# Semaphore credits for the hidden-row stores and the odd expert-row stores, with the waits renumbered to match

A Trainium2 kernel in raw Bass, reviewed for correctness before it was run.

## The reference

~~~python
import numpy as np
import jax
import jax.numpy as jnp
def _softmax(x, axis=-1):
    return jax.nn.softmax(x, axis=axis)
def _gelu(x):
    return jax.nn.gelu(x, approximate=True)
def _silu(x):
    return jax.nn.silu(x)
def _sigmoid(x):
    return jax.nn.sigmoid(x)
def _layernorm(x, axis=-1, eps=1e-05):
    m = jnp.mean(x, axis=axis, keepdims=True)
    v = jnp.var(x, axis=axis, keepdims=True)
    return (x - m) / jnp.sqrt(v + eps)
def _scatter_add(tgt, idx, src, axis=0):
    return tgt.at[idx].add(src)
def _segment_sum(src, seg, n):
    return jax.ops.segment_sum(src, seg, n)
kernel_name = 'mk_adaln_ffn_d1_seqx_r4_c89a0a'
def setup_inputs(seed: int=0):
    np.random.seed(seed)
    _w = jnp.asarray
    def _rec_inputs():
        import jax
        import jax.numpy as jnp
        _rk = jax.random.key(seed)
        x = 7.22e-05 + 1 * jax.random.normal(jax.random.fold_in(_rk, 1), (16, 256, 512), jnp.float32)
        _lenS = 256 - jax.random.randint(jax.random.fold_in(_rk, 7), (16,), 0, max(1, 256 // 4) + 1, jnp.int32)
        _lenS2 = 256 - jax.random.randint(jax.random.fold_in(_rk, 8), (16,), 0, max(1, 256 // 4) + 1, jnp.int32)
        cond_2048 = jax.random.bernoulli(jax.random.fold_in(_rk, 11), 0.5063, (16, 512)).astype(jnp.float32)
        return (x, cond_2048)
    x, cond_2048 = _rec_inputs()
    def _L0_cond_setup():
        import jax, jax.numpy as jnp
        import numpy as np
        NH = 8
        NEG = -1e+30
        key = jax.random.key(seed)
        k1, k2, k3, k4 = jax.random.split(key, 4)
        B, D, T = (4, 256, 512)
        x = jax.random.normal(k1, (B, D, T), dtype=jnp.float32)
        mask = jax.random.randint(k2, (B, T), 0, 2).astype(jnp.float32)
        lim = float(np.sqrt(6.0 / (D + D)))
        Wq = jax.random.uniform(k3, (D, D), dtype=jnp.float32, minval=-lim, maxval=lim)
        Wo = jax.random.uniform(k4, (D, D), dtype=jnp.float32, minval=-lim, maxval=lim)
        return {'x': x, 'mask': mask, 'Wq': Wq, 'Wo': Wo}
    _L0_cond_all = _L0_cond_setup()
    _L0_cond_in = {k: v for k, v in _L0_cond_all.items() if k in ('Wq', 'Wo')}
    del _L0_cond_all
    def _L0_ffn_setup():
        import jax, jax.numpy as jnp
        import numpy as np
        B, S, D, I, E, K = (4, 256, 512, 256, 8, 2)
        key = jax.random.key(seed)
        ks = jax.random.split(key, 7)
        def w(k, shape, fan_in):
            return jax.random.normal(k, shape, dtype=jnp.float32) * fan_in ** (-0.5)
        return {'hidden_states': jax.random.normal(ks[0], (B, S, D), dtype=jnp.float32), 'router_w': w(ks[1], (D, E), D), 'gate_up_w': w(ks[2], (E, D, 2 * I), D), 'down_w': w(ks[3], (E, I, D), I), 'shared_gate_w': w(ks[4], (D, I), D), 'shared_up_w': w(ks[5], (D, I), D), 'shared_down_w': w(ks[6], (I, D), I)}
    _L0_ffn_all = _L0_ffn_setup()
    _L0_ffn_in = {k: v for k, v in _L0_ffn_all.items() if k in ('router_w', 'gate_up_w', 'down_w', 'shared_gate_w', 'shared_up_w', 'shared_down_w')}
    del _L0_ffn_all
    return {'x': x, 'cond_2048': cond_2048, 'L0_cond_Wq': _L0_cond_in['Wq'], 'L0_cond_Wo': _L0_cond_in['Wo'], 'L0_ffn_router_w': _L0_ffn_in['router_w'], 'L0_ffn_gate_up_w': _L0_ffn_in['gate_up_w'], 'L0_ffn_down_w': _L0_ffn_in['down_w'], 'L0_ffn_shared_gate_w': _L0_ffn_in['shared_gate_w'], 'L0_ffn_shared_up_w': _L0_ffn_in['shared_up_w'], 'L0_ffn_shared_down_w': _L0_ffn_in['shared_down_w']}
def reference(x, cond_2048, L0_cond_Wq, L0_cond_Wo, L0_ffn_router_w, L0_ffn_gate_up_w, L0_ffn_down_w, L0_ffn_shared_gate_w, L0_ffn_shared_up_w, L0_ffn_shared_down_w):
    import jax
    import jax.numpy as jnp
    def _L0_cond_ref(x, mask, Wq, Wo):
        import jax, jax.numpy as jnp
        import numpy as np
        NH = 8
        NEG = -1e+30
        B, D, T = x.shape
        dk = D // NH
        scale = 1.0 / jnp.sqrt(jnp.asarray(dk, x.dtype))
        xt = jnp.transpose(x, (0, 2, 1))
        q = xt @ Wq.T
        qh = q.reshape(B, T, NH, dk).transpose(0, 2, 1, 3)
        scores = scale * jnp.einsum('bhqd,bhkd->bhqk', qh, qh)
        cmask = mask[:, None, None, :]
        rmask = mask[:, None, :, None]
        logits = (scores * cmask + (1.0 - cmask) * NEG) * rmask
        attn = jax.nn.softmax(logits, axis=-1)
        ctx = jnp.einsum('bhqk,bhkd->bhqd', attn, qh)
        ctx = ctx.transpose(0, 2, 1, 3).reshape(B, T, D)
        out = ctx @ Wo.T
        return jnp.transpose(out, (0, 2, 1))
    def _L0_ffn_ref(hidden_states, router_w, gate_up_w, down_w, shared_gate_w, shared_up_w, shared_down_w):
        import jax, jax.numpy as jnp
        import numpy as np
        B, S, D, I, E, K = (4, 256, 512, 256, 8, 2)
        Bb, Ss, Dd = hidden_states.shape
        x = hidden_states.reshape(-1, Dd)
        T = x.shape[0]
        shared = jax.nn.silu(x @ shared_gate_w) * (x @ shared_up_w) @ shared_down_w
        logits = x @ router_w
        top_val, top_idx = jax.lax.top_k(logits, K)
        probs = jnp.zeros_like(logits).at[jnp.arange(T)[:, None], top_idx].set(jax.nn.sigmoid(top_val))
        xin = probs.T[:, :, None] * x[None]
        gu = jnp.einsum('etd,edf->etf', xin, gate_up_w)
        gate, up = jnp.split(gu, 2, axis=-1)
        h = jax.nn.silu(gate) * up
        expert_out = jnp.einsum('eti,eid->etd', h, down_w)
        combined = shared + expert_out.sum(axis=0)
        return combined.reshape(Bb, Ss, Dd)
    x = x + _L0_ffn_ref(_L0_cond_ref(x, cond_2048, L0_cond_Wq, L0_cond_Wo), L0_ffn_router_w, L0_ffn_gate_up_w, L0_ffn_down_w, L0_ffn_shared_gate_w, L0_ffn_shared_up_w, L0_ffn_shared_down_w)
    return x
_drawn_inputs = setup_inputs
def setup_inputs(seed=0):
    import zlib
    import numpy as np
    out = dict(_drawn_inputs(seed))
    spreads = {}
    factors = {}
    for name, (base, spread) in spreads.items():
        noise = np.random.default_rng([zlib.crc32(name.encode()), seed]).standard_normal(out[name].shape)
        drawn = base * np.exp(spread * noise) if base else spread * noise
        out[name] = jnp.asarray(drawn.astype(out[name].dtype))
    for name, factor in factors.items():
        out[name] = (out[name] * factor).astype(out[name].dtype)
    return out
~~~

## The kernel before

This version passed the check below.

Parts that the change does not touch are left out, as marked.

~~~python
from contextlib import ExitStack
import concourse.bass as bass
from concourse import mybir
ALU = mybir.AluOpType
ACT = mybir.ActivationFunctionType
AX = mybir.AxisListType
F32 = mybir.dt.float32
I32 = mybir.dt.int32
P = 128
BANK = 512
DK = 32
HEADS_AT_ONCE = P // DK
NEG = -1e30
LOWEST = -3.0e38
FIRST, MIDDLE, LAST = range(3)
MISC = [("q1", 0, "A"), ("prev_recip1", 1, "B"), ("v1", 2, "A"), ("prev_hid0", 3, "A"), ("prev_hid1", 3, "B"),
        ("next_q0", 4, "A"), ("prev_hidT0", 4, "B"), ("prev_hidT1", 5, "A"), ("recip0", 5, "B"),
        ("next_v0", 6, "A"), ("prev_router", 6, "B")]
MISC_SETUP = 5
def misc_list(kind):
    return [m for m in MISC
            if not (kind == FIRST and m[0].startswith("prev")) and not (kind == LAST and m[0].startswith("next"))]
# ... lines 23 to 26 left out
def build(nc, x, cond, wq, wo, router_w, gate_up_w, down_w, sh_gate_w, sh_up_w, sh_down_w, out, stop_after=9):
    B, D, T = x.shape
    E, _, F2 = gate_up_w.shape
    I = F2 // 2
    KD = D // P
    KT = T // P
    NQ = T // P
    G = D // P
    STEPS = G * NQ
    TOKENS = B * D
    TT = TOKENS // P
    SCALE = float(DK) ** -0.5
    LOGIT_NEG = NEG / SCALE
    assert T == BANK and KD == G == 2 and STEPS == 8
    ctx = ExitStack()
    with ctx:
        def sb(name, shape, dt=F32):
            return ctx.enter_context(nc.sbuf_tensor(name, shape, dt))
        def sem(name):
            return ctx.enter_context(nc.semaphore(name))
        bank = [ctx.enter_context(nc.psum_tensor(f"bank{i}", [P, BANK], F32)) for i in range(8)]
# ... lines 48 to 51 left out
        hidden = nc.dram_tensor("hidden_dram", [TOKENS, T], F32)
# ... lines 53 to 60 left out
        def sb(name, shape, dt=F32):
            return attention.enter_context(nc.sbuf_tensor(name, shape, dt))
# ... lines 63 to 91 left out
        ident_cleared = sem("ident_cleared")
        ident_ready = sem("ident_ready")
        misc_written = sem("misc_written")
        misc_emptied = sem("misc_emptied")
        unit_prepared = sem("unit_prepared")
        logits_written = sem("logits_written")
        logits_read = sem("logits_read")
        neg_max_ready = sem("neg_max_ready")
        probs_ready = sem("probs_ready")
        probs_turned = sem("probs_turned")
        even_copied = sem("even_copied")
        odd_copied = sem("odd_copied")
        step_summed = sem("step_summed")
        inv_ready = sem("inv_ready")
        ctx_ready = sem("ctx_ready")
        hidden_stored = sem("hidden_stored")
        block = attention.enter_context(nc.Block())
        def rows(eng, body):
            body(0, FIRST)
            with eng.Fori(1, B - 1) as b:
                body(b, MIDDLE)
            body(B - 1, LAST)
        def has(kind, name):
            return name in [m[0] for m in misc_list(kind)]
        def misc_last():
            return misc_count(B - 1, LAST, misc_list(LAST)[-1][0]) + 1
        @block.sync
        def _(sp):
            sp.dma_start(w_nat[:, 0, :, :], wq.rearrange("(m p) d -> p m d", p=P)).then_inc(wq_loaded, 16)
            sp.dma_start(mask_nat[:, :], cond.rearrange("b (q p) -> (b q) p", p=P)).then_inc(mask_loaded, 16)
            sp.dma_start(mask_row[0][:, :], cond[0:1, :].partition_broadcast(P)).then_inc(mask_row_loaded[0], 16)
            sp.dma_start(x_all[:, 0:KD, :], x[0].rearrange("(k p) t -> p k t", p=P)).then_inc(x_loaded, 16)
            sp.dma_start(w_nat[:, 1, :, :], wo.rearrange("(m p) d -> p m d", p=P)).then_inc(wo_loaded, 16)
            sp.dma_start(router_sb[:, :, :], router_w.rearrange("(k p) e -> p k e", p=P)).then_inc(router_loaded, 16)
            def store_hidden(b, copied):
                sp.wait_ge(misc_emptied, copied)
                sp.dma_start(hidden[bass.ds(b * D, D), :].rearrange("(k p) t -> p k t", p=P), hid[:, :, :])\
                    .then_inc(hidden_stored, 16)
            def body(b, kind):
                if kind != FIRST:
                    sp.wait_ge(unit_prepared, 2 * b)
                sp.dma_start(mask_row[1][:, :], cond[bass.ds(b, 1), :].partition_broadcast(P))\
                    .then_inc(mask_row_loaded[1], 16)
                if kind != LAST:
                    sp.wait_ge(x_loaded, 16 * (b + 1))
                    sp.dma_start(x_all[:, bass.ds((b + 1) * KD, KD), :],
                                 x[bass.ds(b + 1, 1)].rearrange("o (k p) t -> p (o k) t", p=P))\
                        .then_inc(x_loaded, 16)
                    sp.wait_ge(unit_prepared, 2 * b + 1)
                    sp.dma_start(mask_row[0][:, :], cond[bass.ds(b + 1, 1), :].partition_broadcast(P))\
                        .then_inc(mask_row_loaded[0], 16)
                if kind != FIRST:
                    store_hidden(b - 1, misc_count(b, kind, "prev_hid1") + 1)
            for dst, src in zip(shared_in, (sh_gate_w, sh_up_w)):
                sp.dma_start(dst[:, :, :], src.rearrange("(k p) i -> p k i", p=P)).then_inc(shared_loaded, 16)
            sp.dma_start(shared_out[:, :, :], sh_down_w.rearrange("(k p) d -> p k d", p=P)).then_inc(shared_loaded, 16)
            rows(sp, body)
            store_hidden(B - 1, misc_last() + 3)
            sp.wait_ge(hidden_stored, 16 * B)
        @block.gpsimd
        def _(pool):
            nc.gpsimd.memset(ident[:, :], 0.0).then_inc(ident_cleared, 1)
            pool.wait_ge(ident_cleared, 1)
            nc.gpsimd.affine_select(out=ident[:, :], in_=ident[:, :], compare_op=ALU.not_equal, fill=1.0,
                                    base=0, pattern=[[-1, P]], channel_multiplier=1).then_inc(ident_ready, 1)
            def prepare(b, g, loads, q_in_sbuf, steps_before):
                pool.wait_ge(mask_row_loaded[g], 16 * loads)
                if steps_before is not None:
                    pool.wait_ge(probs_ready, 4 * steps_before)
                pool.wait_ge(misc_emptied, 3)
                nc.gpsimd.tensor_scalar(neg_row[g][:, :], mask_row[g][:, :], -LOGIT_NEG, LOGIT_NEG, ALU.mult, ALU.add)
                nc.gpsimd.tensor_copy(unit_scale[g][:, :], row_scale[:, bass.ds(b * NQ, NQ)])
                pool.wait_ge(misc_emptied, q_in_sbuf)
                nc.gpsimd.tensor_tensor(qTm[g][:, :], qT[g][:, :], mask_row[g][:, :], ALU.mult)\
                    .then_inc(unit_prepared, 1)
            prepare(0, 0, 1, 4, None)
            def body(b, kind):
                prepare(b, 1, b + 1, misc_count(b, kind, "q1") + 1, None if kind == FIRST else STEPS * b)
                if kind != LAST:
                    prepare(b + 1, 0, b + 2, misc_count(b, kind, "next_q0") + 1, STEPS * b + NQ)
            rows(pool, body)
        @block.tensor
        def _(pe):
            def turn(dst, src, n=P):
                return nc.tensor.transpose(dst, src, ident[0:n, 0:n])
            def project_q(b, g):
                for k in range(KD):
                    last = nc.tensor.matmul(misc[:, :], wqT[:, k, g * P:(g + 1) * P],
                                            x_all[:, b * KD + k, :] if isinstance(b, int)
                                            else x_all[:, bass.ds(b * KD + k, 1), :].rearrange("p o t -> p (o t)"),
                                            start=(k == 0), stop=(k == KD - 1))
# ... lines 183 to 244 left out
            def turn_probs(m, i, h):
                pe.wait_ge(probs_ready, 4 * m + h + 1)
                copied = even_copied if h % 2 == 0 else odd_copied
                if not (isinstance(m, int) and 2 * m + h // 2 == 0):
                    pe.wait_ge(copied, 2 * m + h // 2)
                for k in range(NQ):
                    last = turn(turn_bank[h % 2][:, k * P:(k + 1) * P], probs[i][:, h, k * P:(k + 1) * P])
                last.then_inc(probs_turned, 1)
            def weigh(m, i, g, q, u):
                pe.wait_ge(even_copied, 2 * m + 2)
                pe.wait_ge(odd_copied, 2 * m + 2)
                if q == 0 and not (isinstance(u, int) and u == 0):
                    pe.wait_ge(ctx_ready, u)
                for k in range(NQ):
# ... lines 259 to 307 left out
            weigh(n - 2, 0, 1, NQ - 2, 2 * B - 1)
            weigh(n - 1, 1, 1, NQ - 1, 2 * B - 1)
            m = misc_last()
            for i, f in enumerate((lambda: recips(2 * B - 1, 1), lambda: hidden_half(B - 1, 0),
                                   lambda: hidden_half(B - 1, 1), lambda: hidden_turn(0),
                                   lambda: hidden_turn(1), route)):
                pe.wait_ge(misc_emptied, m + i)
                f()
        @block.scalar
        def _(act):
            def empty(dst, src, count):
                act.wait_ge(misc_written, count + 1)
                nc.scalar.activation(dst, src, ACT.Copy).then_inc(misc_emptied, 1)
            def empty_misc(b, kind, slot, place):
                for name, s, a in misc_list(kind):
                    if (s, a) != (slot, place):
                        continue
                    c = misc_count(b, kind, name)
                    if name in ("q1", "next_q0"):
                        empty(qT[0 if name == "next_q0" else 1][:, :], misc[:, :], c)
                    elif name in ("v1", "next_v0"):
                        empty(vals[0 if name == "next_v0" else 1][:, :, :], misc[:, :].rearrange("p (k c) -> p k c", k=NQ), c)
                    elif name in ("prev_recip1", "recip0"):
                        u = 2 * b if name == "recip0" else 2 * b - 1
                        if not (isinstance(u, int) and u == 0):
                            act.wait_ge(ctx_ready, u)
                        empty(inv_cols[:, :], misc[:, :], c)
                    elif name == "prev_hid0":
                        if not (isinstance(b, int) and b == 1):
                            act.wait_ge(hidden_stored, 16 * (b - 1))
                        empty(hid[:, 0, :], misc[:, :], c)
                    elif name == "prev_hidT0":
                        empty(hidT[:, 0, :, :], misc[:, :].rearrange("p (k c) -> p k c", k=KT), c)
            def copy_turned(m, i, h):
                act.wait_ge(probs_turned, 4 * m + h + 1)
                if h == 0 and not (isinstance(m, int) and m < 2):
                    act.wait_ge(step_summed, m - 1)
                nc.scalar.activation(probsT[i][:, h, :, :], turn_bank[0][:, :].rearrange("p (k c) -> p k c", k=NQ),
                                     ACT.Copy).then_inc(even_copied, 1)
            def exps(n, i, g, q):
                for h in range(4):
                    if h % 2 == 0:
                        act.wait_ge(neg_max_ready, 2 * n + h // 2 + 1)
                    if not (isinstance(n, int) and n < 2):
                        act.wait_ge(probs_turned, 4 * (n - 2) + h + 1)
                    nc.scalar.activation(probs[i][:, h, :], logit[i][:, h, :], ACT.Exp,
                                         bias=neg_max[:, i, h:h + 1], scale=unit_scale[g][:, q:q + 1],
                                         accum_out=row_sum[:, g, q, h:h + 1]).then_inc(probs_ready, 1)
            empty(wqT[:, :, :], misc[:, :].rearrange("p (k c) -> p k c", k=KD), 0)
            empty(woT[:, :, :], misc[:, :].rearrange("p (k c) -> p k c", k=KD), 1)
            act.wait_ge(misc_written, 3)
            nc.scalar.mul(row_scale[:, :], misc[:, 0:B * NQ], SCALE).then_inc(misc_emptied, 1)
            empty(qT[0][:, :], misc[:, :], 3)
            empty(vals[0][:, :, :], misc[:, :].rearrange("p (k c) -> p k c", k=NQ), 4)
            def body(b, kind):
                for s in range(STEPS):
                    g, q = divmod(s, NQ)
                    n = STEPS * b + s
                    some = kind != FIRST or s >= 1
                    if some:
                        copy_turned(n - 1, (s - 1) % 2, 0)
                    empty_misc(b, kind, s, "A")
                    if some:
                        copy_turned(n - 1, (s - 1) % 2, 2)
                    exps(n, s % 2, g, q)
                    empty_misc(b, kind, s, "B")
            rows(act, body)
            n = STEPS * B
            copy_turned(n - 1, 1, 0)
            copy_turned(n - 1, 1, 2)
            m = misc_last()
            act.wait_ge(ctx_ready, 2 * B - 1)
            empty(inv_cols[:, :], misc[:, :], m)
            act.wait_ge(hidden_stored, 16 * (B - 1))
            empty(hid[:, 0, :], misc[:, :], m + 1)
            empty(hidT[:, 0, :, :], misc[:, :].rearrange("p (k c) -> p k c", k=KT), m + 3)
        @block.vector
        def _(dve):
            def empty(dst, src, count):
                dve.wait_ge(misc_written, count + 1)
                nc.vector.tensor_copy(dst, src).then_inc(misc_emptied, 1)
            def row_logits(b):
                return logits_all[:, bass.ds(b * KD, KD), :]
            def empty_misc(b, kind, slot, place):
                for name, s, a in misc_list(kind):
                    if (s, a) != (slot, place):
                        continue
                    c = misc_count(b, kind, name)
                    if name == "prev_hid1":
                        if not (isinstance(b, int) and b == 1):
                            dve.wait_ge(hidden_stored, 16 * (b - 1))
                        empty(hid[:, 1, :], misc[:, :], c)
                    elif name == "prev_hidT1":
                        empty(hidT[:, 1, :, :], misc[:, :].rearrange("p (k c) -> p k c", k=KT), c)
                    elif name == "prev_router":
                        empty(row_logits(b - 1), misc[:, 0:KD * E].rearrange("p (k e) -> p k e", k=KD), c)
            def copy_turned(m, i, h):
                dve.wait_ge(probs_turned, 4 * m + h + 1)
                if h == 1 and not (isinstance(m, int) and m < 2):
                    dve.wait_ge(step_summed, m - 1)
                nc.vector.tensor_copy(probsT[i][:, h, :, :], turn_bank[1][:, :].rearrange("p (k c) -> p k c", k=NQ))\
                    .then_inc(odd_copied, 1)
            def maxima(n, i, g, q):
                for h in range(4):
                    dve.wait_ge(logits_written, 4 * n + h + 1)
                    if not (isinstance(n, int) and n < 2):
                        dve.wait_ge(probs_ready, 4 * (n - 2) + h + 1)
                    dve.wait_ge(unit_prepared, 1)
                    nc.vector.tensor_tensor_reduce(logit[i][:, h, :], logit_bank[h][:, :], neg_row[g][:, :],
                                                   1.0, LOWEST, ALU.add, ALU.max, row_max[:, i, h:h + 1])\
                        .then_inc(logits_read, 1)
                    if h % 2:
                        dve.wait_ge(logits_read, 4 * n + h + 1)
                        nc.vector.tensor_scalar(neg_max[:, i, h - 1:h + 1], row_max[:, i, h - 1:h + 1],
                                                unit_scale[g][:, q:q + 1], -1.0, ALU.mult, ALU.mult)\
                            .then_inc(neg_max_ready, 1)
            def invert(u, g, n):
                dve.wait_ge(probs_ready, 4 * n + 4)
                nc.vector.reciprocal(inv_sum[:, :, :], row_sum[:, g, :, :].rearrange("p q h -> p (q h)")
# ... lines 427 to 432 left out
                    .then_inc(ctx_ready, 1)
            def body(b, kind):
                for s in range(STEPS):
                    g, q = divmod(s, NQ)
                    n = STEPS * b + s
                    some = kind != FIRST or s >= 1
                    if some:
                        copy_turned(n - 1, (s - 1) % 2, 1)
                    if s == 1 and kind != FIRST:
                        invert(2 * b - 1, 1, STEPS * b - 1)
                    if s == NQ + 1:
                        invert(2 * b, 0, STEPS * b + NQ - 1)
                    maxima(n, s % 2, g, q)
                    if s == 2 and kind != FIRST:
                        normalise(2 * b - 1, 1, STEPS * b - 1, misc_count(b, kind, "prev_recip1") + 1)
                    if s == NQ + 2:
                        normalise(2 * b, 0, STEPS * b + NQ - 1, misc_count(b, kind, "recip0") + 1)
                    empty_misc(b, kind, s, "A")
                    if some:
                        copy_turned(n - 1, (s - 1) % 2, 3)
                    empty_misc(b, kind, s, "B")
            rows(dve, body)
            n = STEPS * B
            copy_turned(n - 1, 1, 1)
            copy_turned(n - 1, 1, 3)
            m = misc_last()
            invert(2 * B - 1, 1, n - 1)
            normalise(2 * B - 1, 1, n - 1, m + 1)
            dve.wait_ge(hidden_stored, 16 * (B - 1))
            empty(hid[:, 1, :], misc[:, :], m + 2)
            empty(hidT[:, 1, :, :], misc[:, :].rearrange("p (k c) -> p k c", k=KT), m + 4)
            empty(row_logits(B - 1), misc[:, 0:KD * E].rearrange("p (k e) -> p k e", k=KD), m + 5)
        attention.close()
        NT = -(-(2 * TOKENS + E * (P - 1)) // (2 * P)) * 2
        KI = I // P
        def sb(name, shape, dt=F32):
            return ctx.enter_context(nc.sbuf_tensor(name, shape, dt))
        gate_up_sb = sb("gate_up_sb", [P, E * KT, F2])
        down_sb = sb("down_sb", [P, E * KI, T])
        experts_loaded = sem("experts_loaded")
        slot_token = sb("slot_token", [P, NT], I32)
        slot_prob = sb("slot_prob", [P, NT])
        tile_expert = sb("tile_expert", [1, NT], I32)
        token_slot = sb("token_slot", [P, 2, TT], I32)
        expert_rows = nc.dram_tensor("expert_rows_dram", [NT * P, T], F32)
        routing = ExitStack()
        ctx.enter_context(routing)
        with routing:
            def rb(name, shape, dt=F32):
                return routing.enter_context(nc.sbuf_tensor(name, shape, dt))
            expert_no = rb("expert_no", [P, TT, E])
            before_e = rb("before_e", [P, E, E])
            tile_no = rb("tile_no", [P, NT])
            place_no = rb("place_no", [P, P])
            token_no = rb("token_no", [P, TT])
            place_i = rb("place_i", [P, P], I32)
            earlier = rb("earlier", [P, P])
# ... lines 490 to 505 left out
            end_tile = rb("end_tile", [P, E])
            passed = rb("passed", [P, NT, E - 1])
            expert_f = rb("expert_f", [P, NT])
            slot_f = rb("slot_f", [P, 2, TT])
            slot_i = rb("slot_i", [P, 2, TT], I32)
# ... lines 511 to 514 left out
            at_place = [rb(f"at_place{i}", [P, P]) for i in range(2)]
            at_tile = [rb(f"at_tile{i}", [P, 2, NT]) for i in range(2)]
            def rsem(name):
                return routing.enter_context(nc.semaphore(name))
# ... lines 519 to 535 left out
            def _(pool):
                kw = dict(allow_small_or_imprecise_dtypes=True)
                nc.gpsimd.iota(expert_no[:, :, :], [[0, TT], [1, E]], base=0, channel_multiplier=0, **kw)
                nc.gpsimd.iota(tile_no[:, :], [[1, NT]], base=0, channel_multiplier=0, **kw)
                nc.gpsimd.iota(place_no[:, :], [[1, P]], base=0, channel_multiplier=0, **kw)
                nc.gpsimd.iota(token_no[:, :], [[P, TT]], base=0, channel_multiplier=1, **kw)
# ... lines 542 to 554 left out
            def _(pe):
# ... lines 556 to 560 left out
                for n in range(2 * TT):
                    pe.wait_ge(pair_ready, n + 1)
                    nc.tensor.matmul(bank[2][:, 0:2 * NT], at_place[n % 2][:, :],
                                     at_tile[n % 2][:, :, :].rearrange("p a b -> p (a b)"),
                                     start=(n == 0), stop=(n == 2 * TT - 1)).then_inc(pair_added, 1)
            @block2.vector
            def _(dve):
# ... lines 568 to 612 left out
                link(v.tensor_tensor(end_tile[:, :], first_tile[:, :], tiles_of[:, :], ALU.add))
                link(v.tensor_tensor(passed[:, :, :], end_tile[:, 0:E - 1].unsqueeze(1).broadcast_to([P, NT, E - 1]),
                                     tile_no[:, :].unsqueeze(2).broadcast_to([P, NT, E - 1]), ALU.is_le))
                link(v.tensor_reduce(expert_f[:, :], passed[:, :, :], AX.X, ALU.add))
                v.tensor_copy(tile_expert[:, :], expert_f[0:1, :])
# ... lines 618 to 638 left out
                dve.wait_ge(pair_added, 2 * TT)
                v.tensor_copy(slot_token[:, :], bank[2][:, 0:NT])
                v.tensor_copy(slot_prob[:, :], bank[2][:, NT:2 * NT])
        experts = ExitStack()
        ctx.enter_context(experts)
        with experts:
            def eb(name, shape, dt=F32):
                return [experts.enter_context(nc.sbuf_tensor(f"{name}{i}", shape, dt)) for i in range(2)]
            def esem(name):
                return experts.enter_context(nc.semaphore(name))
# ... lines 649 to 655 left out
            act_hT = eb("act_hT", [P, KI, P])
            rows_out = eb("rows_out", [P, T])
            inT_bank, gu_bank, hT_bank, out_bank = bank[0:2], bank[2:4], bank[4:6], bank[6:8]
            gathered = [esem(f"gathered{i}") for i in range(2)]
            row_no_ready = esem("row_no_ready")
# ... lines 661 to 667 left out
            h_copied = esem("h_copied")
            down_done = esem("down_done")
            out_copied = esem("out_copied")
            stored = [esem(f"stored{i}") for i in range(2)]
            block3 = experts.enter_context(nc.Block())
            def tiles(eng, body):
                for i in range(2):
                    body(i, i, True)
                with eng.Fori(1, NT // 2) as n:
                    for i in range(2):
                        body(2 * n + i, i, False)
            def ready(n, i, first):
                return 16 if first else 8 * (n - i) + 16
            @block3.gpsimd
            def _(pool):
                def body(n, i, first):
                    if not first:
                        pool.wait_ge(scaled, n - 1)
                    nc.gpsimd.tensor_copy(row_prob[i][:, :], slot_prob[:, bass.ds(n, 1)])
# ... lines 687 to 693 left out
            def _(dve):
                def scale_rows(n, i, first):
                    dve.wait_ge(gathered[i], ready(n, i, first))
                    if not first:
                        dve.wait_ge(in_turned, n - 1)
                    nc.vector.tensor_scalar(rows_scaled[i][:, :], rows_in[i][:, :], row_prob[i][:, 0:1], None, ALU.mult)\
                        .then_inc(scaled, 1)
                def combine(n, i, first):
                    dve.wait_ge(silu_done, n + 1)
                    if not first:
                        dve.wait_ge(h_turned, n - 1)
                    nc.vector.tensor_tensor(act_h[i][:, :], gated[i][:, :], gu_bank[i][:, I:F2], ALU.mult)\
                        .then_inc(h_done, 1)
                def copy_h(n, i, first):
                    dve.wait_ge(h_turned, n + 1)
                    if not first:
                        dve.wait_ge(down_done, n - 1)
                    nc.vector.tensor_copy(act_hT[i][:, :, :],
                                          hT_bank[i][:, 0:I].rearrange("p (k c) -> p k c", k=KI)).then_inc(h_copied, 1)
# ... lines 713 to 716 left out
                tiles(dve, body)
            @block3.scalar
            def _(act):
                def copy_in(n, i, first):
                    act.wait_ge(in_turned, n + 1)
                    if not first:
                        act.wait_ge(gu_done, n - 1)
                    nc.scalar.activation(rows_T[i][:, :, :], inT_bank[i][:, :].rearrange("p (k c) -> p k c", k=KT),
                                         ACT.Copy).then_inc(in_copied, 1)
                def silu(n, i, first):
                    act.wait_ge(gu_done, n + 1)
                    if not first:
                        act.wait_ge(h_done, n - 1)
                    nc.scalar.activation(gated[i][:, :], gu_bank[i][:, 0:I], ACT.Silu).then_inc(silu_done, 1)
                def copy_out(n, i, first):
                    act.wait_ge(down_done, n + 1)
                    if not first:
                        act.wait_ge(stored[i], 8 * (n - i))
                    nc.scalar.activation(rows_out[i][:, :], out_bank[i][:, :], ACT.Copy).then_inc(out_copied, 1)
                copy_in(0, 0, True)
                silu(0, 0, True)
                copy_in(1, 1, True)
                silu(1, 1, True)
                copy_out(0, 0, True)
                with act.Fori(1, NT // 2) as n:
                    copy_in(2 * n, 0, False)
                    silu(2 * n, 0, False)
                    act.wait_ge(down_done, 2 * n)
                    act.wait_ge(stored[1], 16 * (n - 1))
                    nc.scalar.activation(rows_out[1][:, :], out_bank[1][:, :], ACT.Copy).then_inc(out_copied, 1)
                    copy_in(2 * n + 1, 1, False)
                    silu(2 * n + 1, 1, False)
                    copy_out(2 * n, 0, False)
                copy_out(NT - 1, 1, False)
            @block3.sync
            def _(sp):
                def body(n, i, first):
                    sp.wait_ge(out_copied, n + 1)
                    sp.dma_start(expert_rows[bass.ds(n * P, P), :], rows_out[i][:, :]).then_inc(stored[i], 16)
                tiles(sp, body)
                for i in range(2):
                    sp.wait_ge(stored[i], 8 * NT)
            @block3.tensor
            def _(pe):
                pe.wait_ge(experts_loaded, 2 * E * 16)
                def turn_in(n, i, first):
                    pe.wait_ge(scaled, n + 1)
                    if not first:
                        pe.wait_ge(in_copied, n - 1)
                    for k in range(KT):
                        last = nc.tensor.transpose(inT_bank[i][:, k * P:(k + 1) * P],
                                                   rows_scaled[i][:, k * P:(k + 1) * P], ident[:, :])
                    last.then_inc(in_turned, 1)
                def gate_up(n, i, first, e):
                    pe.wait_ge(in_copied, n + 1)
                    if not first:
                        pe.wait_ge(h_done, n - 1)
                    for k in range(KT):
                        w = gate_up_sb[:, bass.ds(e * KT + k, 1), :].rearrange("p o f -> p (o f)")
                        last = nc.tensor.matmul(gu_bank[i][:, :], rows_T[i][:, k, :], w,
                                                start=(k == 0), stop=(k == KT - 1))
                    last.then_inc(gu_done, 1)
                def turn_h(n, i, first):
                    pe.wait_ge(h_done, n + 1)
                    if not first:
                        pe.wait_ge(h_copied, n - 1)
                    for k in range(KI):
                        last = nc.tensor.transpose(hT_bank[i][:, k * P:(k + 1) * P],
                                                   act_h[i][:, k * P:(k + 1) * P], ident[:, :])
                    last.then_inc(h_turned, 1)
                def down(n, i, first, e):
                    pe.wait_ge(h_copied, n + 1)
                    if not first:
                        pe.wait_ge(out_copied, n - 1)
                    for k in range(KI):
                        w = down_sb[:, bass.ds(e * KI + k, 1), :].rearrange("p o f -> p (o f)")
                        last = nc.tensor.matmul(out_bank[i][:, :], act_hT[i][:, k, :], w,
                                                start=(k == 0), stop=(k == KI - 1))
                    last.then_inc(down_done, 1)
                def body(n, i, first):
                    e = pe.value_load(tile_expert[0:1, bass.ds(n, 1)], min_val=0, max_val=E - 1)
# ... lines 798 to 804 left out
        with shared:
            def fb(name, shape, dt=F32):
                return [shared.enter_context(nc.sbuf_tensor(f"{name}{i}", shape, dt)) for i in range(2)]
            def fsem(name):
                return shared.enter_context(nc.semaphore(name))
            tok = fb("tok", [P, KD, T])
            tokT = shared.enter_context(nc.sbuf_tensor("tokT", [P, KT, D], F32))
            sgate = shared.enter_context(nc.sbuf_tensor("sgate", [P, KI, D], F32))
            sh = shared.enter_context(nc.sbuf_tensor("sh", [P, KI, D], F32))
# ... lines 814 to 830 left out
            def row_pairs(eng, body):
                for i in range(2):
                    body(i, i, True)
                with eng.Fori(1, B // 2) as n:
                    for i in range(2):
                        body(2 * n + i, i, False)
            out_rows = out.rearrange("b d t -> (b d) t")
            @block4.sync
            def _(sp):
# ... lines 840 to 842 left out
                def body(b, i, first):
                    if not first:
                        sp.wait_ge(tok_turned, 2 * (b - 1))
                    load(b, i)
                row_pairs(sp, body)
            @block4.scalar
            def _(act):
                def body(b, i, first):
                    for h in range(2):
                        act.wait_ge(tok_turned, 2 * b + h + 1)
                        if h == 0 and not (isinstance(b, int) and b == 0):
                            act.wait_ge(up_done, b)
                        nc.scalar.activation(tokT[:, 2 * h:2 * h + 2, :],
                                             bank[h][:, :].rearrange("p (k c) -> p k c", k=2), ACT.Copy)\
                            .then_inc(tokT_copied, 1)
                    act.wait_ge(up_done, b + 1)
                    if not (isinstance(b, int) and b == 0):
                        act.wait_ge(sh_done, b)
                    nc.scalar.activation(sgate[:, :, :], bank[2][:, :].rearrange("p (k c) -> p k c", k=KI), ACT.Silu)\
# ... lines 862 to 870 left out
            def _(pe):
                pe.wait_ge(shared_loaded, 48)
                def body(b, i, first):
                    later = not (isinstance(b, int) and b == 0)
                    pe.wait_ge(tok_loaded[i], 16 if first else 8 * (b - i) + 16)
                    for h in range(2):
# ... lines 877 to 903 left out
            def _(pool):
                def body(b, i, first):
                    for h in range(KD):
                        n = 2 * b + h
                        if not (isinstance(b, int) and b == 0):
                            pool.wait_ge(total_ready, n - 1)
                        for c in range(2):
# ... lines 911 to 919 left out
            def _(dve):
                def body(b, i, first):
                    dve.wait_ge(sgate_done, b + 1)
                    if not (isinstance(b, int) and b == 0):
                        dve.wait_ge(shared_done, 2 * b)
                    nc.vector.tensor_tensor(sh[:, :, :], sgate[:, :, :],
                                            bank[3][:, :].rearrange("p (k c) -> p k c", k=KI), ALU.mult)\
                        .then_inc(sh_done, 1)
                    for h in range(KD):
                        n = 2 * b + h
                        dve.wait_ge(shared_done, n + 1)
                        if not (isinstance(b, int) and b == 0):
                            dve.wait_ge(out_stored[h], 16 * b)
                        xs = x_all[:, bass.ds(n, 1), :].rearrange("p o t -> p (o t)")
# ... lines 934 to 942 left out
_INS = ["x", "cond_2048", "L0_cond_Wq", "L0_cond_Wo", "L0_ffn_router_w", "L0_ffn_gate_up_w", "L0_ffn_down_w",
        "L0_ffn_shared_gate_w", "L0_ffn_shared_up_w", "L0_ffn_shared_down_w"]
def kernel(**inputs):
    import numpy as np
    import concourse.bacc as bacc
    from concourse.bass_utils import run_bass_kernel_spmd
    nc = bacc.Bacc("TRN2", target_bir_lowering=False, num_devices=1)
    arrays, args = {}, []
    for name in _INS:
        a = np.ascontiguousarray(inputs[name])
        arrays[f"in_{name}"] = a
        args.append(nc.dram_tensor(f"in_{name}", a.shape, mybir.dt.from_np(a.dtype), kind="ExternalInput").ap())
    shape = inputs["x"].shape
    args.append(nc.dram_tensor("out_0", shape, F32, kind="ExternalOutput").ap())
# ... lines 957 to 960 left out
~~~

## The change

The guards on re-use of `hid` and `rows_out[1]` asked for zero completed stores on their first loop trip. The change has the sync engine give `hidden_stored` and `stored[1]` an initial credit of 16, standing for a buffer that starts out free. Every wait on these two semaphores then rises by 16. The special case for `b == 1` goes away, and the last odd tile's `copy_out` is written out with its shifted threshold.

~~~diff
--- before.py
+++ after.py
@@ -116,8 +116,9 @@
         def misc_last():
             return misc_count(B - 1, LAST, misc_list(LAST)[-1][0]) + 1
         @block.sync
         def _(sp):
+            sp.sem_inc(hidden_stored, 16)
             sp.dma_start(w_nat[:, 0, :, :], wq.rearrange("(m p) d -> p m d", p=P)).then_inc(wq_loaded, 16)
             sp.dma_start(mask_nat[:, :], cond.rearrange("b (q p) -> (b q) p", p=P)).then_inc(mask_loaded, 16)
             sp.dma_start(mask_row[0][:, :], cond[0:1, :].partition_broadcast(P)).then_inc(mask_row_loaded[0], 16)
             sp.dma_start(x_all[:, 0:KD, :], x[0].rearrange("(k p) t -> p k t", p=P)).then_inc(x_loaded, 16)
@@ -146,9 +147,9 @@
                 sp.dma_start(dst[:, :, :], src.rearrange("(k p) i -> p k i", p=P)).then_inc(shared_loaded, 16)
             sp.dma_start(shared_out[:, :, :], sh_down_w.rearrange("(k p) d -> p k d", p=P)).then_inc(shared_loaded, 16)
             rows(sp, body)
             store_hidden(B - 1, misc_last() + 3)
-            sp.wait_ge(hidden_stored, 16 * B)
+            sp.wait_ge(hidden_stored, 16 * B + 16)
         @block.gpsimd
         def _(pool):
             nc.gpsimd.memset(ident[:, :], 0.0).then_inc(ident_cleared, 1)
             pool.wait_ge(ident_cleared, 1)
@@ -332,10 +333,9 @@
                         if not (isinstance(u, int) and u == 0):
                             act.wait_ge(ctx_ready, u)
                         empty(inv_cols[:, :], misc[:, :], c)
                     elif name == "prev_hid0":
-                        if not (isinstance(b, int) and b == 1):
-                            act.wait_ge(hidden_stored, 16 * (b - 1))
+                        act.wait_ge(hidden_stored, 16 * b)
                         empty(hid[:, 0, :], misc[:, :], c)
                     elif name == "prev_hidT0":
                         empty(hidT[:, 0, :, :], misc[:, :].rearrange("p (k c) -> p k c", k=KT), c)
             def copy_turned(m, i, h):
@@ -377,9 +377,9 @@
             copy_turned(n - 1, 1, 2)
             m = misc_last()
             act.wait_ge(ctx_ready, 2 * B - 1)
             empty(inv_cols[:, :], misc[:, :], m)
-            act.wait_ge(hidden_stored, 16 * (B - 1))
+            act.wait_ge(hidden_stored, 16 * B)
             empty(hid[:, 0, :], misc[:, :], m + 1)
             empty(hidT[:, 0, :, :], misc[:, :].rearrange("p (k c) -> p k c", k=KT), m + 3)
         @block.vector
         def _(dve):
@@ -393,10 +393,9 @@
                     if (s, a) != (slot, place):
                         continue
                     c = misc_count(b, kind, name)
                     if name == "prev_hid1":
-                        if not (isinstance(b, int) and b == 1):
-                            dve.wait_ge(hidden_stored, 16 * (b - 1))
+                        dve.wait_ge(hidden_stored, 16 * b)
                         empty(hid[:, 1, :], misc[:, :], c)
                     elif name == "prev_hidT1":
                         empty(hidT[:, 1, :, :], misc[:, :].rearrange("p (k c) -> p k c", k=KT), c)
                     elif name == "prev_router":
@@ -457,9 +456,9 @@
             copy_turned(n - 1, 1, 3)
             m = misc_last()
             invert(2 * B - 1, 1, n - 1)
             normalise(2 * B - 1, 1, n - 1, m + 1)
-            dve.wait_ge(hidden_stored, 16 * (B - 1))
+            dve.wait_ge(hidden_stored, 16 * B)
             empty(hid[:, 1, :], misc[:, :], m + 2)
             empty(hidT[:, 1, :, :], misc[:, :].rearrange("p (k c) -> p k c", k=KT), m + 4)
             empty(row_logits(B - 1), misc[:, 0:KD * E].rearrange("p (k e) -> p k e", k=KD), m + 5)
         attention.close()
@@ -741,22 +740,25 @@
                 with act.Fori(1, NT // 2) as n:
                     copy_in(2 * n, 0, False)
                     silu(2 * n, 0, False)
                     act.wait_ge(down_done, 2 * n)
-                    act.wait_ge(stored[1], 16 * (n - 1))
+                    act.wait_ge(stored[1], 16 * n)
                     nc.scalar.activation(rows_out[1][:, :], out_bank[1][:, :], ACT.Copy).then_inc(out_copied, 1)
                     copy_in(2 * n + 1, 1, False)
                     silu(2 * n + 1, 1, False)
                     copy_out(2 * n, 0, False)
-                copy_out(NT - 1, 1, False)
+                act.wait_ge(down_done, NT)
+                act.wait_ge(stored[1], 8 * NT)
+                nc.scalar.activation(rows_out[1][:, :], out_bank[1][:, :], ACT.Copy).then_inc(out_copied, 1)
             @block3.sync
             def _(sp):
+                sp.sem_inc(stored[1], 16)
                 def body(n, i, first):
                     sp.wait_ge(out_copied, n + 1)
                     sp.dma_start(expert_rows[bass.ds(n * P, P), :], rows_out[i][:, :]).then_inc(stored[i], 16)
                 tiles(sp, body)
                 for i in range(2):
-                    sp.wait_ge(stored[i], 8 * NT)
+                    sp.wait_ge(stored[i], 8 * NT + 16 * i)
             @block3.tensor
             def _(pe):
                 pe.wait_ge(experts_loaded, 2 * E * 16)
                 def turn_in(n, i, first):
~~~

## The check

The check is the build for the chip, then a run in the instruction-level simulator with its race detector on. The run must end, and the outputs must be finite and agree with the reference within bounds. The ways it can end:

A. it passes
B. a data race: two accesses to the same memory (SBUF, PSUM or DRAM) that nothing orders, a PSUM bank conflict among them
C. a semaphore race: a wait that different increments can meet, or an increment or clear that is not ordered with a wait and can change what the wait sees
D. deadlock or hang: instructions wait on each other for ever, whether the build finds the cycle, the simulator stops, or the run times out
E. NaN or inf turns up in an output or on the way
F. wrong values: finite, but they differ from the reference by more than the check allows
G. a read of memory that was never written or still holds another tile's data, or an access out of bounds
H. the build refuses the kernel: no space, an operand or instruction that the hardware rules do not allow, or a check of the builder such as low-precision accumulation
I. the chip stops the program with an error

## The review, before the run

The change moves no data and alters no operand. What can break is the count on two semaphores and the order between the new increments and the waits.

**`hidden_stored`, counts.** B is 16. The credit is `sp.sem_inc(hidden_stored, 16)`, and each `store_hidden` adds 16. In row b, `prev_hid0` and `prev_hid1` overwrite `hid` with row b-1, so stores 0 to b-2 must have landed. That is 16 + 16(b-1) = 16b, which is the new wait.
- At b=1 the wait is 16, met by the credit alone.
- At b=15 it is 240 = 16 + 14 stores.
- In the tail it is `16 * B` = 256 = 16 + 15 stores, and store 14 is issued in the LAST body.
- The sync engine ends on `16 * B + 16` = 272 = 16 + 16 stores.

**`hidden_stored`, early satisfaction.** The wait for 16b would be unsafe if store b-1 could add to it. That store sits behind `sp.wait_ge(misc_emptied, copied)`, with `copied` counted past `prev_hid1`. So it follows the Scalar copy into `hid[:, 0, :]` and the Vector copy into `hid[:, 1, :]`, and each of those follows its own wait. Only one possible set of increments reaches each threshold. Partial HWDGE completions therefore cannot fill in for an older store.

**`stored[1]`, counts.** TOKENS is 4096, so NT = ceil(9208 / 256) * 2 = 72. In trip n the Scalar engine copies tile 2n-1, so stores of tiles 1, 3, …, 2n-3 must be complete. That is n-1 stores plus the credit, or 16n, as written.
- At n=1 the credit alone meets the wait.
- At n=35 the wait is 560 = 16 + 34 stores.
- The last copy, tile 71, waits for `8 * NT` = 576 = 16 + 35 stores, and for `down_done` at 72, which is what `copy_out(NT - 1, …)` asked for.
- The closing waits are 576 for i=0 (36 stores) and 592 for i=1 (36 stores and the credit).

**`stored[1]`, early satisfaction.** The store of tile 2n-1 waits for `out_copied` at 2n. The Scalar engine reaches that count only with the copy that follows the wait, so the next store cannot meet it.

**`stored[0]`.** It gets no credit, and its waits still use `8 * (n - i)`: 16 at n=2, after tile 0. `copy_out` is now called only with i=0, so its unshifted threshold is right for every remaining caller.

**Deadlock.** Each credit is the first sync-engine instruction of its block and waits for nothing. The chains from copy to store to next copy are unchanged.

**Memory, PSUM, numerics.** The guards on `hid`, `rows_out` and the PSUM banks demand the same finished work as before. No address, shape, dtype or accumulation flag changes. The dropped `isinstance(b, int) and b == 1` branch never fired for B=16, because there b=1 is a loop register.

**Least trusted place.** A sequencer increment now shares a semaphore with DMA completions. The Trainium skill's page "DMA: Bandwidth & Descriptors" advises a dedicated semaphore that is zero at first DMA use, and here it is 16. A builder check could object. The hardware increments are additive, though, and all thresholds remain multiples of 16. On the ordering side, the credit precedes every store in sync-engine program order, so it is ordered against the DMA increments. Sharing one semaphore between producers is already done: `misc_emptied` is raised by both Scalar and Vector.

A second doubt is `stored[1]` being raised at once on entering its block, when its number may have been freed by the routing block. A clear not ordered before that entry would lose the credit or race with it. The code relies on clean semaphores at block entry elsewhere: `row_no_ready`, `gathered` and `tok_loaded` are all allocated inside later scopes. The `hidden_stored` credit starts beside the first loads of the kernel and has no earlier user.

Chances: A 82%, B 1%, C 7%, D 2%, E 0.5%, F 1%, G 0.5%, H 5%, I 1%.

Forecast: A

## The result

The version passed the check.

## Which parts matter

Each of these was run through the same check:

- the change without its part at lines 150 to 337 (from `sp.wait_ge(hidden_stored, 16 * B)`) of the kernel before: failed with a data race ("RaceCondition: Single-core race (core 0) / WRITE(hid) without proper synchronization with prior op READ(hid) that updates hidden_stored to 32, but this WRITE only waited on hidden_stored >= 16. The prior op is SDMA packets on HWDGE queue of SP (qSPDynamicHW) engines 0,1,2,3,4,5,6,7,8,9,10,11,12,13,14,15 (#15 on engine 0). / Prior Instruction I-119 :  SP DMACopy out=[dt.float32@hidden_dram_set:R[SP_tmp_117][[512, 128], [65536, 2], [1, 512]], R64[SP_bcreg1_lo:SP_bcreg1_hi]] in=[dt.float32@hid_set:[[1024, 128], [512, 2], [1, 512]], R64[SP_bcreg1_lo:SP_bcreg")
- the change without its part at lines 397 to 461 (from `if not (isinstance(b, int) and b == 1):`) of the kernel before: passed the check
- the change without its part at lines 750 to 758 (from `copy_out(NT - 1, 1, False)`) of the kernel before: deadlocked ("DeadlockException: Deadlock detected! / simulate(): machine quiescent with 6 timeline(s) still parked — deadlock: /   core 0 I-3814: parked on SemWait { wait: SyncWait { sync_type: semaphore, id: 140, ant_name: Some("silu_done"), wait_mode: sem_ge_reg, wait_value: None, wait_reg: Some("DVE_tmp_3811") }, receive_overhead_ns: 11 }")

## Why

The change holds because each credit of 16 is matched by 16 more on every wait that needs it, and because the credit needs nothing from the chain that it opens.

**`hid`, Scalar half.** In row b, `prev_hid0` overwrites `hid[:, 0, :]` with row b-1, so stores 0 to b-2 must have landed. The credit plus b-1 stores gives 16 + 16(b-1) = 16b, which is `act.wait_ge(hidden_stored, 16 * b)`.

The run that left out lines 150 to 337 shows the slip. The credit stayed, but the Scalar wait went back to `16 * (b - 1)`. At b=2 that is 16, which the credit alone meets, while store 0 brings the count to 32. The tool printed the same two numbers: a prior `READ(hid)` "that updates hidden_stored to 32, but this WRITE only waited on hidden_stored >= 16". That run also lowered the closing `sp.wait_ge`, whose own effect it does not separate.

**`hid`, Vector half.** The run without lines 397 to 461 passed with the Vector waits left 16 lower, so raising them was not needed to pass here. A second path explains this:
- The Scalar engine waits for the store, which reads both halves of `hid`, then empties `misc` and raises `misc_emptied`.
- The tensor engine refills `misc` only after that.
- The Vector copy waits for `misc_written`.

In the tail the waits of the path can be read. The Scalar `empty(hid[:, 0, :], misc[:, :], m + 1)` raises `misc_emptied` to m+2. `hidden_half(B - 1, 1)` then runs behind `pe.wait_ge(misc_emptied, m + i)` with i=2. The Vector `empty(hid[:, 1, :], misc[:, :], m + 2)` waits for `misc_written` at m+3. Inside the loop the tensor engine's wait is in lines left out, so the same path there is an inference.

**`rows_out[1]`.** In trip n the Scalar engine copies tile 2n-1, after n-1 earlier odd stores. With the credit that is `act.wait_ge(stored[1], 16 * n)`. The last odd tile, 71, follows 35 stores, so it waits for 16 + 560 = 576, or `8 * NT` with NT = 72. The old `copy_out(NT - 1, 1, False)` would ask for 560, one store too few once the credit exists (not run alone).

**The credit itself.** The run without lines 750 to 758 kept the wait for 16n but lost the credit, and it deadlocked.
- In the Scalar stream at n=1, the wait for `stored[1]` at 16 stands before the copy that raises `out_copied` to 2.
- In the sync stream, `sp.wait_ge(out_copied, n + 1)`, which is 2 for tile 1, stands before the first store that raises `stored[1]`.

So the Scalar engine waits for the sync engine's store, and the sync engine waits for the Scalar copy. The one waiter printed is parked on `silu_done` through `DVE_tmp_3811`. By count the Scalar engine stops after three SiLUs, so a Vector wait for a fourth fits. The other parked waiters are not printed.

**No early satisfaction.** At most one store is in flight on each of the two semaphores, since each copy waits for the store before it and each store waits for its copy. Partial DMA increments therefore cannot meet a threshold early.

**Not settled.** The following were not run alone: dropping the `hidden_stored` credit, leaving the Scalar tail at `16 * (B - 1)`, reverting only the loop wait to `16 * (n - 1)`, and lowering either closing wait.

## On a chip

The Trainium skill's page "DMA: Bandwidth & Descriptors" says a semaphore used for DMA should be dedicated and must be 0 at its first DMA use; here both credited semaphores stand at 16. The simulator accepted this, but nothing shown tells whether a run on a chip does.

## The review in hindsight

The forecast was right. What decided it was counting every threshold as credit plus finished stores, then asking whether the next store could meet the wait early: "Only one possible set of increments reaches each threshold." The remark that each credit "waits for nothing" was also the right closure for deadlock, and the run without the `stored[1]` credit deadlocked, which fits the cycle that it avoids.

One thing left unsaid: the review's "each of those follows its own wait" is right, but it does not say that another path also orders the Vector copy. The run with the Vector waits left 16 lower passed, so that path covers the store that the lower wait misses. The tail shows it: `pe.wait_ge(misc_emptied, m + i)` puts the second half's matmul behind the Scalar copy of the first half, and hence behind the Scalar wait. Leaving this out did not change the verdict.

The two doubts it named, the builder's view of a DMA semaphore starting at 16 and a clear at block entry, did not come up in the check.

## What to carry to other kernels

When a semaphore gets an initial credit, list every wait on it and check that each rises by the same amount. If the semaphore counts DMAs, first weigh the rule under On a chip: this pass does not show that a credit on it is safe there. A wait left low can be met one store too early and let a buffer be overwritten in flight, and a raised wait without the credit can close a cycle on the first trip. Before calling a wait essential, look for another chain that already orders the same accesses: here, in the tail, a chain through `misc` also orders the Vector copy into `hid`.
